# Reordering of the prologue: constant-term matmuls, second-part scale setup and input differences moved to other places and engines

A Trainium2 kernel in Tile, reviewed for correctness before it was run.

## The reference

~~~python
import numpy as np
import jax
import jax.numpy as jnp
def _softmax(x, axis=-1):
    return jax.nn.softmax(x, axis=axis)
def _gelu(x):
    return jax.nn.gelu(x, approximate=True)
def _silu(x):
    return jax.nn.silu(x)
def _sigmoid(x):
    return jax.nn.sigmoid(x)
def _layernorm(x, axis=-1, eps=1e-05):
    m = jnp.mean(x, axis=axis, keepdims=True)
    v = jnp.var(x, axis=axis, keepdims=True)
    return (x - m) / jnp.sqrt(v + eps)
def _scatter_add(tgt, idx, src, axis=0):
    return tgt.at[idx].add(src)
def _segment_sum(src, seg, n):
    return jax.ops.segment_sum(src, seg, n)
kernel_name = 'mk_cond_resid_d1_seqx_r4_586c96'
def setup_inputs(seed: int=0):
    np.random.seed(seed)
    _w = jnp.asarray
    def _rec_inputs():
        import jax
        import jax.numpy as jnp
        _rk = jax.random.key(seed)
        x = -0.0003929 + 0.9999 * jax.random.normal(jax.random.fold_in(_rk, 1), (128, 64, 1024), jnp.float32)
        _lenS = 64 - jax.random.randint(jax.random.fold_in(_rk, 7), (128,), 0, max(1, 64 // 4) + 1, jnp.int32)
        _lenS2 = 64 - jax.random.randint(jax.random.fold_in(_rk, 8), (128,), 0, max(1, 64 // 4) + 1, jnp.int32)
        cond_512 = 0.00782532 + 1.00527 * jax.random.normal(jax.random.fold_in(_rk, 11), (128, 128), jnp.float32)
        return (x, cond_512)
    x, cond_512 = _rec_inputs()
    def _L0_cond_setup():
        import jax, jax.numpy as jnp
        from jax import lax
        import numpy as np
        CIN, COUT, K, STYLE_DIM = (64, 64, 3, 128)
        N_LAYERS = 4
        TYPES = ('same', 'upsample', 'same', 'downsample')
        SCALE = 1.0 / float(np.sqrt(CIN * K ** 2))
        EPS = 1e-08
        _BK = np.array([1.0, 3.0, 3.0, 1.0], dtype=np.float32)
        BLUR_K = _BK / _BK.sum()
        def _blur(x, kern, pad):
            B, C, _ = x.shape
            xp = jnp.pad(x, ((0, 0), (0, 0), (pad[0], pad[1])))
            w = jnp.broadcast_to(kern.astype(x.dtype)[None, None, :], (C, 1, kern.shape[0]))
            return lax.conv_general_dilated(xp, w, (1,), 'VALID', feature_group_count=C, dimension_numbers=('NCH', 'OIH', 'NCH'))
        def _conv_same(x, w):
            p = (K - 1) // 2
            return lax.conv_general_dilated(x[None], w, (1,), [(p, p)], dimension_numbers=('NCH', 'OIH', 'NCH'))[0]
        def _conv_down(x, w):
            return lax.conv_general_dilated(x[None], w, (2,), 'VALID', dimension_numbers=('NCH', 'OIH', 'NCH'))[0]
        def _conv_up(x, w_t):
            return lax.conv_transpose(x[None], w_t, (2,), 'VALID', dimension_numbers=('NCH', 'IOH', 'NCH'), transpose_kernel=True)[0]
        def _layer(x, style, w, b, mw, mb, typ):
            s = style @ mw.T + mb
            weight = SCALE * w * s[:, None, :, None]
            demod = lax.rsqrt(jnp.sum(weight * weight, axis=(2, 3)) + EPS)
            weight = weight * demod[:, :, None, None]
            blur_k = jnp.asarray(BLUR_K)
            if typ == 'same':
                out = jax.vmap(_conv_same)(x, weight) + b[None, :, None]
            elif typ == 'upsample':
                out = jax.vmap(_conv_up)(x, weight.transpose(0, 2, 1, 3)) + b[None, :, None]
                out = _blur(out, 2.0 * blur_k, (1, 1))
            elif typ == 'downsample':
                xb = _blur(x, blur_k, (2, 2))
                out = jax.vmap(_conv_down)(xb, weight) + b[None, :, None]
            else:
                raise NotImplementedError(typ)
            return out
        key = jax.random.key(seed)
        ks = jax.random.split(key, 6)
        B, L = (16, 1024)
        return {'x': jax.random.normal(ks[0], (B, CIN, L), dtype=jnp.float32), 'style': jax.random.normal(ks[1], (B, STYLE_DIM), dtype=jnp.float32), 'weights': jax.random.normal(ks[2], (N_LAYERS, COUT, CIN, K), dtype=jnp.float32), 'biases': jax.random.normal(ks[3], (N_LAYERS, COUT), dtype=jnp.float32) * 0.1, 'mod_w': jax.random.normal(ks[4], (N_LAYERS, CIN, STYLE_DIM), dtype=jnp.float32) / np.sqrt(STYLE_DIM), 'mod_b': 1.0 + 0.1 * jax.random.normal(ks[5], (N_LAYERS, CIN), dtype=jnp.float32)}
    _L0_cond_all = _L0_cond_setup()
    _L0_cond_in = {k: v for k, v in _L0_cond_all.items() if k in ('weights', 'biases', 'mod_w', 'mod_b')}
    del _L0_cond_all
    return {'x': x, 'cond_512': cond_512, 'L0_cond_weights': _L0_cond_in['weights'], 'L0_cond_biases': _L0_cond_in['biases'], 'L0_cond_mod_w': _L0_cond_in['mod_w'], 'L0_cond_mod_b': _L0_cond_in['mod_b']}
def reference(x, cond_512, L0_cond_weights, L0_cond_biases, L0_cond_mod_w, L0_cond_mod_b):
    import jax
    import jax.numpy as jnp
    def _L0_cond_ref(x, style, weights, biases, mod_w, mod_b):
        import jax, jax.numpy as jnp
        from jax import lax
        import numpy as np
        CIN, COUT, K, STYLE_DIM = (64, 64, 3, 128)
        N_LAYERS = 4
        TYPES = ('same', 'upsample', 'same', 'downsample')
        SCALE = 1.0 / float(np.sqrt(CIN * K ** 2))
        EPS = 1e-08
        _BK = np.array([1.0, 3.0, 3.0, 1.0], dtype=np.float32)
        BLUR_K = _BK / _BK.sum()
        def _blur(x, kern, pad):
            B, C, _ = x.shape
            xp = jnp.pad(x, ((0, 0), (0, 0), (pad[0], pad[1])))
            w = jnp.broadcast_to(kern.astype(x.dtype)[None, None, :], (C, 1, kern.shape[0]))
            return lax.conv_general_dilated(xp, w, (1,), 'VALID', feature_group_count=C, dimension_numbers=('NCH', 'OIH', 'NCH'))
        def _conv_same(x, w):
            p = (K - 1) // 2
            return lax.conv_general_dilated(x[None], w, (1,), [(p, p)], dimension_numbers=('NCH', 'OIH', 'NCH'))[0]
        def _conv_down(x, w):
            return lax.conv_general_dilated(x[None], w, (2,), 'VALID', dimension_numbers=('NCH', 'OIH', 'NCH'))[0]
        def _conv_up(x, w_t):
            return lax.conv_transpose(x[None], w_t, (2,), 'VALID', dimension_numbers=('NCH', 'IOH', 'NCH'), transpose_kernel=True)[0]
        def _layer(x, style, w, b, mw, mb, typ):
            s = style @ mw.T + mb
            weight = SCALE * w * s[:, None, :, None]
            demod = lax.rsqrt(jnp.sum(weight * weight, axis=(2, 3)) + EPS)
            weight = weight * demod[:, :, None, None]
            blur_k = jnp.asarray(BLUR_K)
            if typ == 'same':
                out = jax.vmap(_conv_same)(x, weight) + b[None, :, None]
            elif typ == 'upsample':
                out = jax.vmap(_conv_up)(x, weight.transpose(0, 2, 1, 3)) + b[None, :, None]
                out = _blur(out, 2.0 * blur_k, (1, 1))
            elif typ == 'downsample':
                xb = _blur(x, blur_k, (2, 2))
                out = jax.vmap(_conv_down)(xb, weight) + b[None, :, None]
            else:
                raise NotImplementedError(typ)
            return out
        out = x
        for i, typ in enumerate(TYPES):
            out = _layer(out, style, weights[i], biases[i], mod_w[i], mod_b[i], typ)
        return out
    x = x + _L0_cond_ref(x, cond_512, L0_cond_weights, L0_cond_biases, L0_cond_mod_w, L0_cond_mod_b)
    return x
_drawn_inputs = setup_inputs
def setup_inputs(seed=0):
    import zlib
    import numpy as np
    out = dict(_drawn_inputs(seed))
    spreads = {}
    factors = {}
    for name, (base, spread) in spreads.items():
        noise = np.random.default_rng([zlib.crc32(name.encode()), seed]).standard_normal(out[name].shape)
        drawn = base * np.exp(spread * noise) if base else spread * noise
        out[name] = jnp.asarray(drawn.astype(out[name].dtype))
    for name, factor in factors.items():
        out[name] = (out[name] * factor).astype(out[name].dtype)
    return out
~~~

## The kernel before

This version passed the check below.

~~~python
from contextlib import ExitStack
import concourse.bass as bass
import concourse.tile as tile
from concourse import mybir
from concourse._compat import with_exitstack
F32 = mybir.dt.float32
AF = mybir.ActivationFunctionType
ALU = mybir.AluOpType
PSUM = bass.MemoryType.PSUM
NL = 4
C = 64
K = 3
EPS = 1e-8
SCALE = 1.0 / float((C * K**2) ** 0.5)
BLUR2 = [x / 32.0 for x in (1.0, 6.0, 15.0, 20.0, 15.0, 6.0, 1.0)]
@with_exitstack
def kernel_body(
    ctx: ExitStack,
    tc: tile.TileContext,
    x: bass.AP,
    x_ends: bass.AP,
    params_s: bass.AP,
    params_io: bass.AP,
    params_oi: bass.AP,
    out: bass.AP,
):
    nc = tc.nc
    B, _, L = x.shape
    P = 128
    NP = B // 2
    NQ = B // 4
    H = L // 2
    HB = B // 2
    NT = 9
    T, Bo = slice(0, C), slice(C, P)
    HALF = (T, Bo)
    nc_v, nc_a, nc_g = nc.vector, nc.scalar, nc.gpsimd
    ctx.enter_context(tc.manual_schedule())
    const = ctx.enter_context(tc.tile_pool(name="const", bufs=1))
    setup = ctx.enter_context(tc.tile_pool(name="setup", bufs=2))
    wd_pool = ctx.enter_context(tc.tile_pool(name="wd_pool", bufs=4))
    s_pool = ctx.enter_context(tc.tile_pool(name="s_pool", bufs=4))
    r_pool = ctx.enter_context(tc.tile_pool(name="r_pool", bufs=4))
    wf_pool = ctx.enter_context(tc.tile_pool(name="wf_pool", bufs=3))
    tpool = ctx.enter_context(tc.tile_pool(name="tpool", bufs=4))
    mpool = ctx.enter_context(tc.tile_pool(name="mpool", bufs=2))
    gpool = ctx.enter_context(tc.tile_pool(name="gpool", bufs=2))
    opool = ctx.enter_context(tc.tile_pool(name="opool", bufs=4))
    ps_conv = ctx.enter_context(tc.tile_pool(name="ps_conv", bufs=2, space=PSUM))
    ps_w = ctx.enter_context(tc.tile_pool(name="ps_w", bufs=1, space=PSUM))
    ps_y = ctx.enter_context(tc.tile_pool(name="ps_y", bufs=1, space=PSUM))
    NM = NL * C
    par_s = const.tile([P, NM + B + 2 * NL], F32, name="par_s")
    par_io = const.tile([P, (NL + 1) * K * C], F32, name="par_io")
    par_oi = const.tile([P, NL * K * C + C], F32, name="par_oi")
    nc.sync.dma_start(par_s, params_s)
    nc.scalar.dma_start(par_io[T], params_io)
    nc.sync.dma_start(par_io[Bo], params_io)
    for rows in HALF:
        nc.sync.dma_start(par_oi[rows], params_oi)
    mwT = par_s[:, :NM].rearrange("s (l c) -> s l c", l=NL)
    styT = par_s[:, NM : NM + B]
    mb = par_s[:, NM + B : NM + B + NL]
    bb = par_s[:, NM + B + NL :]
    wio = par_io[:, : NL * K * C].rearrange("i (l k o) -> i l k o", l=NL, k=K)
    w1r = par_io[:, NL * K * C :].rearrange("i (k o) -> i k o", k=K)
    woi = par_oi[:, : NL * K * C].rearrange("o (l k i) -> o l k i", l=NL, k=K)
    idn = par_oi[:, NL * K * C :]
    NX = 6
    Xs = [const.tile([P, L + 4], F32, name=f"X{i}") for i in range(NX)]
    def load(p):
        if p < NP:
            src = x[2 * p : 2 * p + 2].rearrange("s c l -> (s c) l")
            nc.sync.dma_start(Xs[p % NX][:, 1 : L + 1], src)
    one = const.tile([P, 1], F32, name="one")
    eps = const.tile([P, 1], F32, name="eps")
    Z = const.tile([P, 512], F32, name="Z")
    E = const.tile([P, NT, C], F32, name="E")
    nc_v.memset(one, 1.0)
    nc_v.memset(Z, 0.0)
    nc_v.memset(E, 0.0)
    nc_v.memset(eps, EPS)
    nc_a.activation(one, one, AF.Sqrt)
    for X in Xs:
        nc_g.memset(X[:, 0:1], 0.0)
        nc_g.memset(X[:, L + 1 : L + 4], 0.0)
    for p in range(NX):
        load(p)
    Xe = const.tile([P, B, 8], F32, name="Xe")
    def unit(pool, name):
        if pool is ps_w:
            return [pool.tile([P, 512], F32, tag=f"u{r}", name=f"{name}_{r}") for r in range(2)]
        t = pool.tile([P, 2, 512], F32, tag="u", name=name)
        return [t[:, r, :] for r in range(2)]
    NB = 170
    Y = ps_y.tile([P, 2, 512], F32, name="Y")
    Yv = Y[:, :, : 2 * NB].rearrange("c s (i j) -> c s i j", i=2)
    def zeros_to_y(sets, n):
        for i in range(sets):
            rows = HALF[i % 2]
            for cols in HALF:
                nc.tensor.matmul(
                    Y[cols, i % 2, :n], Z[rows, :C], Z[rows, :n], start=True, stop=True
                )
    sc, ssq, var, dm, nw = (
        const.tile([P, NL, B], F32, name=n) for n in ("sc", "ssq", "var", "dm", "nw")
    )
    wsq = const.tile([P, NL, K, C], F32, name="wsq")
    q2 = const.tile([P, NL, C], F32, name="q2")
    mbs = const.tile([P, NL], F32, name="mbs")
    def by_layer(ps, bs):
        n = bs.stop - bs.start
        return ps[:, : NL * n].rearrange("c (l b) -> c l b", l=NL)
    def mod_matmul(bs, ps):
        for l in range(NL):
            for cols in HALF:
                nc.tensor.matmul(
                    by_layer(ps, bs)[cols, l], mwT[:, l], styT[:, bs], start=True, stop=True
                )
    def mod_scale(bs, src):
        m = mbs[:, :, None].to_broadcast([P, NL, bs.stop - bs.start])
        nc_v.scalar_tensor_tensor(
            sc[:, :, bs], by_layer(src, bs), SCALE, m, op0=ALU.mult, op1=ALU.add
        )
        nc_v.tensor_mul(ssq[:, :, bs], sc[:, :, bs], sc[:, :, bs])
    def var_matmul(bs, ps):
        for l in range(NL):
            for cols in HALF:
                nc.tensor.matmul(
                    by_layer(ps, bs)[cols, l], q2[T, l, :], ssq[T, l, bs], start=True, stop=True
                )
    def var_root(bs, src):
        nc_a.activation(nw[:, :, bs], by_layer(src, bs), AF.Sqrt, bias=eps)
        nc_v.tensor_scalar(var[:, :, bs], by_layer(src, bs), EPS, None, op0=ALU.add)
    def var_inverse(bs, ls=slice(0, NL)):
        nc_v.reciprocal(dm[:, ls, bs], nw[:, ls, bs])
    d2 = const.tile([P, 16], F32, name="d2")
    n2 = const.tile([P, 16], F32, name="n2")
    def newton(v, y, n):
        nc_v.tensor_mul(n, y, v)
        nc_v.scalar_tensor_tensor(n, n, -0.5, y, op0=ALU.mult, op1=ALU.mult)
        nc_v.scalar_tensor_tensor(y, n, 1.5, y, op0=ALU.add, op1=ALU.mult)
    def first_inverse(bs):
        nc_v.reciprocal(d2, nw[:, 2, bs])
        newton(var[:, 2, bs], d2, n2)
    def var_newton(bs):
        newton(var[:, :, bs], dm[:, :, bs], nw[:, :, bs])
    ALT, ODD, DOWN = slice(0, 4, 2), slice(1, 4, 2), (slice(3, 4), slice(1, 2))
    tA, tB, tC, t0, t02, t3 = (
        const.tile([P, NQ, 2], F32, name=n) for n in ("tA", "tB", "tC", "t0", "t02", "t3")
    )
    def table(eng, t, bs, upper, lower, src, mul):
        qs = slice(bs.start // 4, bs.stop // 4)
        for rows, sel in ((T, upper), (Bo, lower)):
            sel = sel if isinstance(sel, tuple) else (sel,)
            n = 2 // len(sel)
            for i, s in enumerate(sel):
                v = src.rearrange("c (q s) -> c q s", s=4)[rows, :, s]
                dst = t[rows, qs, n * i : n * (i + 1)]
                if isinstance(mul, float):
                    eng.tensor_scalar_mul(dst, v, mul)
                else:
                    m = mul.rearrange("c (q s) -> c q s", s=4)[rows, :, s]
                    eng.tensor_mul(dst, v, m)
    def table_A(bs, d):
        table(nc_v, tA, bs, slice(0, 4, 3), slice(1, 3), sc[:, 3, bs], d)
    def tables_s(bs):
        table(nc_g, tB, bs, ALT, DOWN, sc[:, 2, bs], sc[:, 1, bs])
        table(nc_g, t0, bs, ALT, ODD, sc[:, 0, bs], 1.0)
        table(nc_g, t02, bs, ALT, ODD, sc[:, 0, bs], 2.0)
    def tables_d(bs):
        first, last = slice(0, 2), slice(2, 4)
        table(nc_g, tC, bs, first, last, dm[:, 1, bs], dm[:, 0, bs])
        table(nc_g, t3, bs, ALT, ODD, dm[:, 3, bs], var[:, 3, bs])
    def tables(bs):
        table_A(bs, dm[:, 2, bs])
        tables_s(bs)
        tables_d(bs)
    def blur(i, j):
        for b in range(i, j):
            dst = E[:, b : b + K, :]
            nc_v.scalar_tensor_tensor(dst, w1r, BLUR2[b], dst, op0=ALU.mult, op1=ALU.add)
    w3 = wio[:, 3]
    Wq = {}
    chain = {}
    def scaled_copy(eng, dst, src, f):
        if eng is nc_a:
            nc_a.activation(dst, src, AF.Copy, scale=f)
        else:
            eng.tensor_scalar(dst, src, f, None, op0=ALU.mult)
    def scale3(q, engs=(nc_a, nc_a)):
        wd = []
        for j in range(2):
            t = wd_pool.tile([P, K * C], F32, tag="wd", name=f"wd{q}_{j}")
            scaled_copy(
                engs[j], t, w3.rearrange("c k o -> c (k o)"), tA[:, q, j : j + 1]
            )
            wd.append(t)
        chain[q] = wd
    def stage1(q, pool=None, engs=(nc_a, nc_a), between=None):
        wd = chain[q]
        ps = unit(pool or ps_w, f"psS{q}")
        for k in range(K):
            for r, rows in enumerate(HALF):
                for c, cols in enumerate(HALF):
                    src = wd[c if r == 0 else 1 - c]
                    nc.tensor.matmul(
                        ps[r][cols, k * C : (k + K) * C],
                        woi[rows, 2, k, :],
                        src[rows, :],
                        start=(k == 0),
                        stop=(k == K - 1),
                        skip_group_check=True,
                    )
        if between:
            between()
        st = []
        for r in range(2):
            t = s_pool.tile([P, 5, C], F32, tag="S", name=f"S{q}_{r}")
            scaled_copy(
                engs[r], t.rearrange("c a o -> c (a o)"), ps[r][:, : 5 * C], tB[:, q, r : r + 1]
            )
            st.append(t)
        chain[q] = st
        return ps
    def stage2(q, pool=None, engs=(nc_a, nc_a), between=None):
        st = chain[q]
        ps = unit(pool or ps_w, f"psR{q}")
        for n, e in enumerate((-2, -1, 0, 1, 2, 3, 4, 5, 6)):
            if e % 2 == 0:
                a, lo, m = slice(0, 5, 2), e // 2 + 1, 3
            else:
                a, lo, m = slice(1, 4, 2), (e + 3) // 2, 2
            for r, rows in enumerate(HALF):
                for c, cols in enumerate(HALF):
                    src = st[c if r == 0 else 1 - c]
                    nc.tensor.matmul(
                        ps[r][cols, lo * C : (lo + m) * C],
                        E[rows, e + 2, :],
                        src[rows, a, :],
                        start=(n == 0),
                        stop=(n == 8),
                        skip_group_check=True,
                    )
        if between:
            between()
        rt = []
        for r in range(2):
            t = r_pool.tile([P, 7, C], F32, tag="R", name=f"R{q}_{r}")
            scaled_copy(
                engs[r], t.rearrange("c t o -> c (t o)"), ps[r][:, : 7 * C], tC[:, q, r : r + 1]
            )
            rt.append(t)
        chain[q] = rt
        return ps
    def stage3(q, part, pool=None, engs=(nc_a, nc_a)):
        rt = chain[q]
        ps = unit(pool or ps_w, f"psW{q}_{part}")
        if part == 0:
            Wq[q] = (
                wf_pool.tile([P, 2, NT, C], F32, tag="Wf", name=f"Wf{q}"),
                wf_pool.tile([P, 3, 2, K, C], F32, tag="H", name=f"H{q}"),
            )
        W = Wq[q][0]
        t_lo, t_hi = ((0, 5), (5, 9))[part]
        order = (0, 1, 2) if part == 0 else (2, 1, 0)
        for k in order:
            lo, hi = max(t_lo, k), min(t_hi, 7 + k)
            for r, rows in enumerate(HALF):
                for c, cols in enumerate(HALF):
                    nc.tensor.matmul(
                        ps[r][cols, (lo - t_lo) * C : (hi - t_lo) * C],
                        woi[rows, 0, k, :],
                        rt[c][rows, lo - k : hi - k, :],
                        start=(k == order[0]),
                        stop=(k == order[-1]),
                        skip_group_check=True,
                    )
        for r in range(2):
            one, two = t0[:, q, r : r + 1], t02[:, q, r : r + 1]
            p3 = ps[r][:, : 6 * C].rearrange("c (g t o) -> c g t o", g=2, t=K)
            if part == 0:
                w3_ = W[:, r, :6, :].rearrange("c (g t) o -> c g t o", t=K)
                scaled_copy(engs[r], w3_[:, :, :2], p3[:, :, :2], one)
                scaled_copy(engs[r], W[:, r, 2, :], ps[r][:, 2 * C : 3 * C], two)
            else:
                scaled_copy(engs[r], W[:, r, 5:9:3, :], p3[:, :, 0], two)
                scaled_copy(
                    engs[r],
                    W[:, r, 6:8, :].rearrange("c t o -> c (t o)"),
                    ps[r][:, C : 3 * C],
                    one,
                )
        return ps
    def residual(q):
        W = Wq[q][0]
        for r in range(2):
            v = W[:, r, 4, :]
            nc_v.scalar_tensor_tensor(v, idn, t3[:, q, r : r + 1], v, op0=ALU.mult, op1=ALU.add)
    def combine(q):
        W, H_ = Wq[q]
        chain.pop(q)
        a, b, c = (W[:, :, i::K, :] for i in range(K))
        h1, h2, h3 = (H_[:, i] for i in range(3))
        nc_v.scalar_tensor_tensor(h2, c, 0.5, a, op0=ALU.mult, op1=ALU.add)
        nc_v.tensor_add(h1, h2, b)
        nc_v.scalar_tensor_tensor(h3, c, 1.5, h2, op0=ALU.mult, op1=ALU.add)
        nc_v.tensor_sub(h2, h2, b)
        nc_v.scalar_tensor_tensor(h3, b, 2.0, h3, op0=ALU.mult, op1=ALU.add)
    NJ = 2 * NB + 2
    HO = 3 * NB
    Ts = {}
    Gs = {}
    part = {}
    SLOT = {0: 0, 4: 1, 1: 2, 2: 3, 3: 4}
    def at(buf, i):
        return buf[:, i : i + 3 * NJ - 2 : 3]
    def pre1(p):
        if p >= NP:
            return
        X = Xs[p % NX]
        Ts[p] = t = tpool.tile([P, 5, NJ], F32, tag="T", name=f"T{p}")
        Gs[p] = g = gpool.tile([P, 3 * NJ + 1], F32, tag="G", name=f"G{p}")
        n = 3 * NJ + 1
        nc_v.scalar_tensor_tensor(
            g, X[:, 1 : n + 1], 0.5, X[:, :n], op0=ALU.mult, op1=ALU.subtract
        )
        nc_g.tensor_add(t[:, 2], at(g, 2), at(g, 1))
        nc_g.tensor_sub(t[:, 3], at(g, 2), at(g, 1))
    def pre2a(p):
        if p < NP:
            X, t = Xs[p % NX], Ts[p]
            nc_v.tensor_sub(t[:, 4], at(X, 3), at(X, 1))
            load(p + NX)
    def pre2b(p):
        if p >= NP:
            return
        t, g = Ts[p], Gs.pop(p)
        def both(i):
            v = at(g, i)
            return bass.AP(v.tensor, v.offset, [list(v.ap[0]), [1, 2], [3, NJ]])
        nc_v.tensor_sub(t[:, 0:2], both(2), both(0))
    def pre2(p):
        pre2a(p)
        pre2b(p)
    def product(p, m, ps):
        W, H_ = Wq[p // 2]
        r0 = p % 2
        for g in range(3):
            for s, rows in enumerate(HALF):
                for h, cols in enumerate(HALF):
                    if m in (0, 4):
                        w = W[rows, r0, K * g + m // 2, :]
                    else:
                        w = H_[rows, m - 1, r0, g, :]
                    j = NB * h + g
                    nc.tensor.matmul(
                        ps[cols, s, :],
                        w,
                        Ts[p][rows, SLOT[m], j : j + NB],
                        start=(g == 0 and m not in (0, 4)),
                        stop=(g == 2),
                        skip_group_check=True,
                    )
    def m_tile(tag, p, shape=(2, NB)):
        return mpool.tile([P, *shape], F32, tag=tag, name=f"{tag}_{p}")
    def convA12(p):
        if p >= NP:
            return
        ps = ps_conv.tile([P, 2, 512], F32, tag="u", name=f"psA{p}")
        m = [ps[:, :, i * NB : (i + 1) * NB] for i in range(3)]
        product(p, 1, m[0])
        product(p, 2, m[1])
        part[p] = m
    def convA3(p):
        if p >= NP:
            return
        m = part[p]
        product(p, 3, m[2])
        m1 = m_tile("m1", p)
        m3 = m_tile("m3", p, (2, 2, NB))
        nc_a.activation(m1, m[0], AF.Copy, scale=-1.0)
        nc_a.activation(m3[:, :, 0, :], m[2], AF.Copy, scale=1.0 / 6.0)
        nc_a.activation(m3[:, :, 1, :], m[2], AF.Copy, scale=4.0 / 6.0)
        part[p] = (m1, m[1], m3)
    def seed1(p):
        if p >= NP:
            return
        m1, m2, m3 = part.pop(p)
        u, v = m_tile("u", p), m_tile("v", p)
        nc_v.scalar_tensor_tensor(u, m2, -1.0 / 3.0, m1, op0=ALU.mult, op1=ALU.add)
        nc_v.scalar_tensor_tensor(v, m2, 1.0 / 3.0, m1, op0=ALU.mult, op1=ALU.add)
        part[p] = m3, u, v
    y1s = {}
    def seed2(p):
        if p >= NP:
            return
        m3, u, v = part.pop(p)
        y1s[p] = y1 = m_tile("y1", p)
        nc_v.tensor_add(Yv, u[:, :, None, :].to_broadcast([P, 2, 2, NB]), m3)
        nc_v.scalar_tensor_tensor(y1, m3[:, :, 0, :], 2.0, v, op0=ALU.mult, op1=ALU.add)
    def seed(p):
        seed1(p)
        seed2(p)
    os = {}
    def convB(p, between=None):
        product(p, 0, Yv[:, :, 0, :])
        if between:
            between()
        product(p, 4, Yv[:, :, 1, :])
        Ts.pop(p)
        os[p] = opool.tile([P, 2, HO], F32, tag="o", name=f"o{p}")
    def output(p, s):
        b = 2 * p + s
        o = os[p][:, s, :].rearrange("c (j i) -> c i j", i=3)
        for dst, src in ((o[:, 0::2], Yv[:, s]), (o[:, 1], y1s[p][:, s])):
            nc_a.activation(
                dst, src, AF.Identity, bias=oc[:, b : b + 1], scale=dm[:, 3, b : b + 1]
            )
    def store_row(p):
        o = os.pop(p)
        for h, rows in enumerate(HALF):
            n = min(HO, L - 6 - HO * h)
            dst = out[2 * p : 2 * p + 2, :, 3 + HO * h : 3 + HO * h + n]
            nc.sync.dma_start(dst.rearrange("s c l -> c s l"), o[rows, :, :n])
    raw = [const.tile([P, 2, 512], F32, name=f"raw{i}") for i in range(2)]
    turn = [0]
    def slot(matmuls, *ns):
        ps = unit(ps_w, "psE")
        matmuls(ps)
        turn[0] ^= 1
        r = raw[turn[0]]
        for i, n in enumerate(ns):
            nc_a.copy(r[:, i, :n], ps[i][:, :n])
    def last(i, n, j):
        return raw[turn[0]][:, i, : n * j].rearrange("c (b j) -> c b j", j=j)
    a1, b1s, c0f, c2f, Da, oc = (
        const.tile([P, B], F32, name=n) for n in ("a1", "b1s", "c0f", "c2f", "Da", "oc")
    )
    wsum = const.tile([P, 3, C], F32, name="wsum")
    cc = [const.tile([P, B], F32, name=f"cc{l}") for l in range(2)]
    def weight_sums():
        for i, w in enumerate((woi[:, 1], wio[:, 2], wio[:, 3])):
            nc_g.tensor_add(wsum[:, i, :], w[:, 0, :], w[:, 1, :])
            nc_g.tensor_add(wsum[:, i, :], wsum[:, i, :], w[:, 2, :])
    def vectors(bs, eng=nc_v):
        n = bs.stop - bs.start
        eng.tensor_mul(a1[:, bs], sc[:, 2, bs], sc[:, 1, bs])
        eng.tensor_mul(Da[:, bs], sc[:, 3, bs], dm[:, 2, bs])
        eng.tensor_mul(c0f[:, bs], dm[:, 1, bs], bb[:, 0:1].to_broadcast([P, n]))
        eng.tensor_mul(b1s[:, bs], sc[:, 2, bs], bb[:, 1:2].to_broadcast([P, n]))
        eng.tensor_mul(c2f[:, bs], sc[:, 3, bs], bb[:, 2:3].to_broadcast([P, n]))
    def const_matmul(l, bs, ps):
        src = c0f if l == 0 else cc[l - 1]
        for cols in HALF:
            nc.tensor.matmul(
                ps[cols, : bs.stop - bs.start], wsum[T, l, :], src[T, bs], start=True, stop=True
            )
    def const_rest(l, bs, src):
        src = src[:, : bs.stop - bs.start]
        if l == 2:
            nc_v.tensor_mul(oc[:, bs], src, dm[:, 3, bs])
            nc_v.tensor_scalar(oc[:, bs], oc[:, bs], bb[:, 3:4], None, op0=ALU.add)
        else:
            add, f = ((b1s, 2.0), (c2f, 1.0))[l]
            nc_v.tensor_mul(cc[l][:, bs], src, (a1, Da)[l][:, bs])
            nc_v.scalar_tensor_tensor(
                cc[l][:, bs], add[:, bs], f, cc[l][:, bs], op0=ALU.mult, op1=ALU.add
            )
    Xm = const.tile([P, B, 8], F32, name="Xm")
    Xs0 = [Xm[:, :HB], Xm[:, HB:]]
    a0, c0, a2, c2 = (const.tile([P, HB], F32, name=n) for n in ("a0", "c0", "a2", "c2"))
    g1 = const.tile([P, 6, C], F32, name="g1")
    g3 = const.tile([P, 6, C], F32, name="g3")
    Ye = [const.tile([P, HB, 8], F32, name=f"Ye{s}") for s in range(2)]
    Ue = [const.tile([P, HB, 11], F32, name=f"Ue{s}") for s in range(2)]
    Ve = [const.tile([P, HB, 12], F32, name=f"Ve{s}") for s in range(2)]
    Oe = const.tile([P, B, 3], F32, name="Oe")
    def zeros():
        for t in Ye:
            nc_g.memset(t[:, :, 0:1], 0.0)
            nc_g.memset(t[:, :, 7:8], 0.0)
        for t in Ue:
            nc_g.memset(t[:, :, 0:1], 0.0)
            nc_g.memset(t[:, :, 10:11], 0.0)
        for t in Ve:
            nc_g.memset(t[:, :, 0:2], 0.0)
            nc_g.memset(t[:, :, 10:12], 0.0)
        nc_g.memset(g1, 0.0)
        nc_g.memset(g3, 0.0)
    def spread(t, n):
        return t[:, :, None].to_broadcast([P, t.shape[1], n])
    def blurred(g, src, k1, k3):
        for b, f in enumerate((k1, k3, k3, k1)):
            dst = g[:, b : b + K, :]
            nc_v.scalar_tensor_tensor(dst, src, f, dst, op0=ALU.mult, op1=ALU.add)
    def setup0():
        nc_v.tensor_tensor(Xm, Xe, spread(sc[:, 0, :], 8), op=ALU.mult)
        for rows, bs in ((T, slice(0, HB)), (Bo, slice(HB, B))):
            nc_v.tensor_mul(a0[rows], dm[rows, 1, bs], dm[rows, 0, bs])
            nc_v.tensor_copy(c0[rows], c0f[rows, bs])
    def setup1():
        blurred(g1, woi[:, 1], 0.25, 0.75)
    def setup2():
        blurred(g3, wio[:, 3], 0.125, 0.375)
        for rows, bs in ((T, slice(0, HB)), (Bo, slice(HB, B))):
            nc_v.tensor_copy(a2[rows], Da[rows, bs])
            nc_v.tensor_copy(c2[rows], c2f[rows, bs])
    def ends_matmul(ps, n, taps, weight, moving):
        for i in range(taps):
            for r, rows in enumerate(HALF):
                for c, cols in enumerate(HALF):
                    nc.tensor.matmul(
                        ps[r][cols, : HB * n].rearrange("c (b j) -> c b j", j=n),
                        weight(i, r, c)[rows],
                        moving(i, r, c)[rows],
                        start=(i == 0),
                        stop=(i == taps - 1),
                    )
    def ends0(ps):
        ends_matmul(
            ps, 6, K, lambda i, r, c: wio[:, 0, i, :], lambda i, r, c: Xs0[c][:, :, i : i + 6]
        )
    def scaled(dst, s, n, a, c):
        nc_v.tensor_tensor(dst, last(s, HB, n), spread(a, n), op=ALU.mult)
        nc_v.tensor_tensor(dst, dst, spread(c, n), op=ALU.add)
    def rest0(s):
        scaled(Ye[s][:, :, 1:7], s, 6, a0, c0)
    def ends1(part):
        n = 5 - part
        def weight(i, r, c):
            return g1[:, 2 * i + (part if c == 0 else 1 - part), :]
        def moving(i, r, c):
            col = 2 - i + (c + part if c else 0)
            return Ye[c][:, :, col : col + n]
        return lambda ps: ends_matmul(ps, n, K, weight, moving)
    def rest1(part):
        n = 5 - part
        for h in range(2):
            bs = slice(h * HB, (h + 1) * HB)
            dst = Ue[h][:, :, 1 + part : 10 : 2]
            nc_v.tensor_tensor(dst, last(h, HB, n), spread(a1[:, bs], n), op=ALU.mult)
    def rest1_bias(h):
        bs = slice(h * HB, (h + 1) * HB)
        dst = Ue[h][:, :, 1:10]
        nc_v.scalar_tensor_tensor(
            dst, spread(b1s[:, bs], 9), 2.0, dst, op0=ALU.mult, op1=ALU.add
        )
        for rows, col in ((T, 1), (Bo, 9)):
            dst = Ue[h][rows, :, col]
            nc_v.scalar_tensor_tensor(
                dst, b1s[rows, bs], -0.25, dst, op0=ALU.mult, op1=ALU.add
            )
    def ends2(ps):
        ends_matmul(
            ps,
            8,
            K,
            lambda i, r, c: wio[:, 2, i, :],
            lambda i, r, c: Ue[c][:, :, i + r : i + r + 8],
        )
    def rest2(s):
        scaled(Ve[s][:, :, 2:10], s, 8, a2, c2)
    def ends3(ps):
        ends_matmul(
            ps,
            3,
            6,
            lambda i, r, c: g3[:, i, :],
            lambda i, r, c: Ve[c][:, :, i + 2 * c : i + 2 * c + 5 : 2],
        )
    def rest3():
        for h in range(2):
            bs = slice(h * HB, (h + 1) * HB)
            nc_v.tensor_tensor(Oe[:, bs], last(h, HB, 3), spread(dm[:, 3, bs], 3), op=ALU.mult)
    def rest3_bias():
        for rows, xs in ((T, slice(1, 4)), (Bo, slice(4, 7))):
            nc_v.scalar_tensor_tensor(
                Oe[rows], Oe[rows], bb[rows, 3:4], Xe[rows, :, xs], op0=ALU.add, op1=ALU.add
            )
    def store(i, of):
        bs = slice(i * (B // of), (i + 1) * (B // of))
        for rows, ls in ((T, slice(0, 3)), (Bo, slice(L - 3, L))):
            nc.sync.dma_start(out[bs, :, ls].rearrange("b c j -> c b j"), Oe[rows, bs])
    PART = slice(0, 16), slice(16, 32), slice(32, B)
    def constant(l, ps):
        ps = ps[1][:, 512 - 32 :]
        const_matmul(l, PART[0], ps)
        return lambda: const_rest(l, PART[0], ps)
    pm = [unit(ps_conv, f"psM{i}") for i in range(2)]
    BOTH = nc_a, nc_v
    zeros_to_y(2, 512)
    nc_v.tensor_scalar_mul(mbs, mb, SCALE)
    mod_matmul(PART[0], pm[0][0])
    nc_a.activation(wsq[T, :2], wio[T, :2], AF.Square)
    nc_v.tensor_mul(wsq[T, 2:], wio[T, 2:], wio[T, 2:])
    zeros_to_y(4, 256)
    mod_scale(PART[0], pm[0][0])
    nc_v.tensor_add(q2[T], wsq[T, :, 0, :], wsq[T, :, 1, :])
    nc_v.tensor_add(q2[T], q2[T], wsq[T, :, 2, :])
    tables_s(PART[0])
    var_matmul(PART[0], pm[0][1])
    blur(0, 1)
    var_root(PART[0], pm[0][1])
    zeros_to_y(4, 256)
    weight_sums()
    first_inverse(PART[0])
    table_A(PART[0], d2)
    scale3(0, BOTH)
    scale3(1)
    blur(1, 7)
    stage1(0, None, BOTH)
    mod_matmul(PART[1], pm[1][0])
    zeros_to_y(1, 256)
    var_inverse(PART[0])
    var_newton(PART[0])
    tables_d(PART[0])
    vectors(PART[0], nc_g)
    def meanwhile():
        pre1(0)
        pre2a(0)
        mod_scale(PART[1], pm[1][0])
        var_matmul(PART[1], pm[1][1])
    stage2(0, None, BOTH, meanwhile)
    zeros_to_y(2, 512)
    pre1(1)
    stage3(0, 0, None, BOTH)
    scale3(2)
    add0 = constant(0, stage1(1, ps_conv))
    pre2a(1)
    var_root(PART[1], pm[1][1])
    add0()
    stage3(0, 1, None, BOTH)
    add1 = constant(1, stage1(2, ps_conv))
    residual(0)
    combine(0)
    add1()
    ps = stage2(1, ps_conv)
    pre2b(0)
    pre2b(1)
    convA12(0)
    convA3(0)
    stage3(1, 0)
    add2 = constant(2, ps)
    scale3(3)
    pre1(2)
    seed(0)
    add2()
    convA12(1)
    stage3(1, 1)
    convA3(1)
    var_inverse(PART[1])
    var_newton(PART[1])
    tables(PART[1])
    vectors(PART[1], nc_g)
    residual(1)
    combine(1)
    pre2(2)
    pre1(3)
    nc.sync.dma_start(Xe, x_ends)
    zeros()
    REST = PART[2]
    n, n1 = (bs.stop - bs.start for bs in (REST, PART[1]))
    def scales_and_constant(matmul, l):
        def f(ps):
            matmul(REST, ps[0])
            const_matmul(l, PART[1], ps[1])
        return f
    def const1(l):
        const_rest(l, PART[1], raw[turn[0]][:, 1, :])
    SLOTS = {
        0: (scales_and_constant(mod_matmul, 0), NL * n, n1),
        1: (scales_and_constant(var_matmul, 1), NL * n, n1),
        2: (lambda ps: const_matmul(2, PART[1], ps[0]), n1),
        5: (lambda ps: const_matmul(0, REST, ps[0]), n),
        6: (lambda ps: const_matmul(1, REST, ps[0]), n),
        7: (lambda ps: const_matmul(2, REST, ps[0]), n),
        8: (ends0, HB * 6, HB * 6),
        10: (ends1(0), HB * 5, HB * 5),
        11: (ends1(1), HB * 4, HB * 4),
        14: (ends2, HB * 8, HB * 8),
        16: (ends3, HB * 3, HB * 3),
    }
    def after(side):
        return raw[turn[0]][:, side, :]
    EXTRA = {
        (0, 1): lambda: (mod_scale(REST, after(0)), const1(0)),
        (1, 1): lambda: (var_root(REST, after(0)), const1(1)),
        (2, 0): lambda: var_inverse(REST, slice(0, 2)),
        (2, 1): lambda: (const_rest(2, PART[1], after(0)), var_inverse(REST, slice(2, 4))),
        (3, 0): lambda: var_newton(REST),
        (3, 1): lambda: (tables(REST), vectors(REST, nc_g)),
        (4, 1): setup0,
        (5, 1): lambda: const_rest(0, REST, after(0)),
        (6, 0): setup1,
        (6, 1): lambda: const_rest(1, REST, after(0)),
        (7, 0): setup2,
        (7, 1): lambda: const_rest(2, REST, after(0)),
        (8, 1): lambda: rest0(0),
        (9, 0): lambda: rest0(1),
        (10, 1): lambda: rest1(0),
        (11, 1): lambda: rest1(1),
        (12, 1): lambda: rest1_bias(0),
        (13, 0): lambda: rest1_bias(1),
        (14, 1): lambda: rest2(0),
        (15, 0): lambda: rest2(1),
        (16, 1): rest3,
        (17, 0): rest3_bias,
    }
    ENDS = 32
    def stores(q, half):
        for i in range(half, ENDS, 2):
            if 17 + i * 14 // ENDS == q:
                store(i, ENDS)
    for q in range(NQ):
        p = 2 * q
        c, s = q + 2, q + 3
        if c < NQ:
            stage2(c)
        convB(p)
        output(p, 0)
        if c < NQ:
            stage3(c, 0)
        output(p, 1)
        store_row(p)
        convA12(p + 2)
        seed1(p + 1)
        pre2(p + 3)
        seed2(p + 1)
        if c < NQ:
            stage3(c, 1)
        convA3(p + 2)
        if c < NQ:
            residual(c)
            combine(c)
        EXTRA.get((q, 0), lambda: None)()
        stores(q, 0)
        side = SLOTS.get(q)
        convB(p + 1, (lambda: slot(*side)) if side else None)
        output(p + 1, 0)
        output(p + 1, 1)
        store_row(p + 1)
        pre1(p + 4)
        seed(p + 2)
        pre2(p + 4)
        if s < NQ:
            stage1(s)
        if s + 1 < NQ:
            scale3(s + 1)
        EXTRA.get((q, 1), lambda: None)()
        stores(q, 1)
        pre1(p + 5)
        convA12(p + 3)
        convA3(p + 3)
def kernel(x, cond_512, L0_cond_weights, L0_cond_biases, L0_cond_mod_w, L0_cond_mod_b):
    import numpy as np
    import concourse.bacc as bacc
    from concourse.bass_utils import run_bass_kernel_spmd
    x, cond, wts, bs, mw, mb = (
        np.asarray(a)
        for a in (x, cond_512, L0_cond_weights, L0_cond_biases, L0_cond_mod_w, L0_cond_mod_b)
    )
    L = x.shape[2]
    zero = np.zeros_like(x[:, :, :1])
    ends = np.stack(
        [np.concatenate(e, 2) for e in ((zero, x[:, :, :7]), (x[:, :, L - 7 :], zero))]
    )
    twice = lambda a: np.concatenate([a, a], 0)
    flat = lambda a: a.reshape(C, -1)
    mod = mw.transpose(2, 0, 1)
    ins = {
        "x": x,
        "x_ends": ends.transpose(0, 2, 1, 3).reshape(2 * C, -1, 8),
        "params_s": np.concatenate(
            [
                mod.reshape(mod.shape[0], -1),
                cond.T,
                twice(mb.T),
                twice(bs.T),
            ],
            1,
        ),
        "params_io": np.concatenate(
            [
                flat(wts.transpose(2, 0, 3, 1)),
                flat(wts[1].transpose(1, 2, 0)[:, ::-1]),
            ],
            1,
        ),
        "params_oi": np.concatenate(
            [flat(wts.transpose(1, 0, 3, 2)), np.eye(C, dtype=np.float32)], 1
        ),
    }
    nc = bacc.Bacc("TRN2", target_bir_lowering=False, num_devices=1)
    arrays, args = {}, []
    for name, a in ins.items():
        a = np.ascontiguousarray(a)
        arrays[f"in_{name}"] = a
        args.append(
            nc.dram_tensor(f"in_{name}", a.shape, mybir.dt.from_np(a.dtype), kind="ExternalInput").ap()
        )
    args.append(nc.dram_tensor("out_0", x.shape, F32, kind="ExternalOutput").ap())
    with tile.TileContext(nc) as tc:
        kernel_body(tc, *args)
    r = run_bass_kernel_spmd(nc, [arrays], core_ids=[0])
    return r.results[0]["out_0"]
~~~

## The change

The change shortens the stretch before the steady loop. The small constant-term matmuls now issue inside `stage1`, between its matmuls and its evacuation, so TensorE does not wait for ScalarE's copies first, or between two convolution products. The inverse roots and tables of the first 16 samples come before the first weight stage. The variance of the second 16 samples is computed late, in a `ps_w` unit. The first three `pre2a` differences move from VectorE to GpSimd, and the filler matmuls into `Y` are redistributed.

~~~diff
--- before.py
+++ after.py
@@ -212,9 +212,9 @@
                         stop=(k == K - 1),
                         skip_group_check=True,
                     )
         if between:
-            between()
+            between(ps)
         st = []
         for r in range(2):
             t = s_pool.tile([P, 5, C], F32, tag="S", name=f"S{q}_{r}")
             scaled_copy(
@@ -242,9 +242,9 @@
                         stop=(n == 8),
                         skip_group_check=True,
                     )
         if between:
-            between()
+            between(ps)
         rt = []
         for r in range(2):
             t = r_pool.tile([P, 7, C], F32, tag="R", name=f"R{q}_{r}")
             scaled_copy(
@@ -326,12 +326,12 @@
             g, X[:, 1 : n + 1], 0.5, X[:, :n], op0=ALU.mult, op1=ALU.subtract
         )
         nc_g.tensor_add(t[:, 2], at(g, 2), at(g, 1))
         nc_g.tensor_sub(t[:, 3], at(g, 2), at(g, 1))
-    def pre2a(p):
+    def pre2a(p, eng=nc_v):
         if p < NP:
             X, t = Xs[p % NX], Ts[p]
-            nc_v.tensor_sub(t[:, 4], at(X, 3), at(X, 1))
+            eng.tensor_sub(t[:, 4], at(X, 3), at(X, 1))
             load(p + NX)
     def pre2b(p):
         if p >= NP:
             return
@@ -582,12 +582,12 @@
         bs = slice(i * (B // of), (i + 1) * (B // of))
         for rows, ls in ((T, slice(0, 3)), (Bo, slice(L - 3, L))):
             nc.sync.dma_start(out[bs, :, ls].rearrange("b c j -> c b j"), Oe[rows, bs])
     PART = slice(0, 16), slice(16, 32), slice(32, B)
-    def constant(l, ps):
-        ps = ps[1][:, 512 - 32 :]
-        const_matmul(l, PART[0], ps)
-        return lambda: const_rest(l, PART[0], ps)
+    def constant(l):
+        return lambda ps: const_matmul(l, PART[0], ps[0][:, 512 - 32 :])
+    def constant_rest(l, ps):
+        const_rest(l, PART[0], ps[0][:, 512 - 32 :])
     pm = [unit(ps_conv, f"psM{i}") for i in range(2)]
     BOTH = nc_a, nc_v
     zeros_to_y(2, 512)
     nc_v.tensor_scalar_mul(mbs, mb, SCALE)
@@ -601,62 +601,64 @@
     tables_s(PART[0])
     var_matmul(PART[0], pm[0][1])
     blur(0, 1)
     var_root(PART[0], pm[0][1])
-    zeros_to_y(4, 256)
+    zeros_to_y(6, 256)
     weight_sums()
     first_inverse(PART[0])
     table_A(PART[0], d2)
     scale3(0, BOTH)
     scale3(1)
-    blur(1, 7)
-    stage1(0, None, BOTH)
-    mod_matmul(PART[1], pm[1][0])
-    zeros_to_y(1, 256)
+    blur(1, 3)
     var_inverse(PART[0])
     var_newton(PART[0])
     tables_d(PART[0])
     vectors(PART[0], nc_g)
-    def meanwhile():
-        pre1(0)
-        pre2a(0)
-        mod_scale(PART[1], pm[1][0])
-        var_matmul(PART[1], pm[1][1])
-    stage2(0, None, BOTH, meanwhile)
+    stage1(0, None, BOTH)
+    zeros_to_y(2, 256)
+    blur(3, 7)
+    pre1(0)
+    stage2(0, None, BOTH)
+    pre2a(0, nc_g)
+    mod_matmul(PART[1], pm[1][0])
     zeros_to_y(2, 512)
     pre1(1)
     stage3(0, 0, None, BOTH)
+    pre2a(1, nc_g)
     scale3(2)
-    add0 = constant(0, stage1(1, ps_conv))
-    pre2a(1)
-    var_root(PART[1], pm[1][1])
-    add0()
+    ps1 = stage1(1, ps_conv, between=constant(0))
+    mod_scale(PART[1], pm[1][0])
+    constant_rest(0, ps1)
     stage3(0, 1, None, BOTH)
-    add1 = constant(1, stage1(2, ps_conv))
+    ps2 = stage1(2, ps_conv, between=constant(1))
     residual(0)
     combine(0)
-    add1()
-    ps = stage2(1, ps_conv)
+    constant_rest(1, ps2)
+    ps1 = stage2(1, ps_conv)
     pre2b(0)
+    convA12(0)
+    constant(2)(ps1)
+    convA3(0)
     pre2b(1)
-    convA12(0)
-    convA3(0)
+    constant_rest(2, ps1)
     stage3(1, 0)
-    add2 = constant(2, ps)
     scale3(3)
     pre1(2)
+    pre2a(2, nc_g)
     seed(0)
-    add2()
     convA12(1)
     stage3(1, 1)
+    residual(1)
+    combine(1)
     convA3(1)
+    ps = unit(ps_w, "psV")[0]
+    var_matmul(PART[1], ps)
+    var_root(PART[1], ps)
     var_inverse(PART[1])
     var_newton(PART[1])
     tables(PART[1])
     vectors(PART[1], nc_g)
-    residual(1)
-    combine(1)
-    pre2(2)
+    pre2b(2)
     pre1(3)
     nc.sync.dma_start(Xe, x_ends)
     zeros()
     REST = PART[2]
~~~

## The check

The check is the build for the chip, then a run in the instruction-level simulator with its race detector on. The run must end, and the outputs must be finite and agree with the reference within bounds. The ways it can end:

A. it passes
B. a data race: two accesses to the same memory (SBUF, PSUM or DRAM) that nothing orders, a PSUM bank conflict among them
C. a semaphore race: a wait that different increments can meet, or an increment or clear that is not ordered with a wait and can change what the wait sees
D. deadlock or hang: instructions wait on each other for ever, whether the build finds the cycle, the simulator stops, or the run times out
E. NaN or inf turns up in an output or on the way
F. wrong values: finite, but they differ from the reference by more than the check allows
G. a read of memory that was never written or still holds another tile's data, or an access out of bounds
H. the build refuses the kernel: no space, an operand or instruction that the hardware rules do not allow, or a check of the builder such as low-precision accumulation
I. the chip stops the program with an error

## The review, before the run

`manual_schedule()` keeps each engine in program order. The risks are therefore slot order, PSUM banks shared by engines, and values used before they are produced.

**ps_conv slots (tag `u`, two buffers).** First writes run psM0, psM1, psS1, psS2, psR1, psA0, psA1.
- psS1 replaces psM0, whose last reader is `var_root(PART[0], ...)`.
- psS2 replaces psM1, last read by `mod_scale(PART[1], pm[1][0])`. That call is above `stage1(2, ...)`.
- psR1 replaces psS1, last read by `constant_rest(0, ps1)` before `ps1` is rebound.
- psA0 replaces psS2, last read by `constant_rest(1, ps2)`, which comes earlier.
- psA1 replaces psR1. `constant_rest(2, ps1)` precedes `convA12(1)`.

No old tile is touched after its successor's first write, so no slot cycle appears.

**ps_w.** `unit(ps_w, "psV")[0]` follows `stage3(1, 1)`, and the next user is `stage2(2)` in the loop. Its second tile is never written. `slot` already does that for q = 2, 5, 6 and 7.

**Constant columns in bank 0.** Columns 480..495 are clear of the 320 used by `stage1` and the 448 used by `stage2`. `const_matmul` has `start=True`, which clears written-bits over the bank but not data. The stage group has stopped, so nothing accumulates there afterwards. `convA12`/`convA3` already read columns whose bits a later start cleared.

The move to `ps[0]` keeps the writer on row half `T`, the row tile that filled that bank. Without an evacuation in between, bank 1 would have mixed row tiles.

**Readers of that bank.** ScalarE reads columns 0..319 and VectorE reads 480..495, both after TensorE. The old order chained them through the TensorE write; the new one does not. Safety rests on Tile's same-bank tracking. Two sites in the passing version have the same shape: `var_root` reads one bank from both engines, and `seed1` reads `m[1]` while ScalarE reads `m[2]`. This spot deserves the least trust.

**Written-bits of Y.** `convB` accumulates onto the VectorE seed with no start, so every bit must be set. The last filler is still `zeros_to_y(2, 512)`, covering both banks, both column halves and all 512 columns. It precedes `seed(0)`, and the 256-column fillers come before it.

**Production before use.**
- `vectors(PART[0], nc_g)` and `weight_sums()` precede `constant(0)`.
- `cc[0]` is written before `stage1(2)`, and `cc[1]` before `constant(2)(ps1)`.
- `blur(0,1)`, `blur(1,3)` and `blur(3,7)` cover all seven steps before `stage2(0)`.
- `tables_d(PART[0])` precedes the use of `tC` in `stage2(0)`.
- `first_inverse` reads `nw` before `var_newton` overwrites it.
- `mod_scale(PART[1])` writes `ssq` before the late `var_matmul`. `tables(PART[1])` still precedes `scale3(4)`.

**Input differences on GpSimd.** `pre2a` touches SBUF only and uses strided operands like those in `pre1`. `load(p + NX)` follows it and now waits on VectorE (`pre1`) and GpSimd; both reads are tracked. `pre2a(0)`, `pre2a(1)` and `pre2a(2)` each follow their `pre1`, and `t[:, 4]` is ready before `convA3`. `pre2b(0)` precedes `pre1(2)` and `pre2b(1)` precedes `pre1(3)`, so `gpool`'s two buffers suffice.

**Other pools.** `scale3(2)` follows `stage1(0)`, and `scale3(3)` follows `stage1(1)`. Four `wd` buffers are enough. `combine(1)` works on `Wq[1]`, while `convA12(1)` and `convA3(1)` use `Wq[0]`.

**Signatures.** Only `stage1` and `stage2` now call `between(ps)`. `convB` still calls `between()` with its argument-free lambda. No reference to `add0`, `add1`, `add2` or `meanwhile` remains.

**Reads of unwritten memory.** `const_matmul` and `var_matmul` write both column halves, so all 128 partitions that are read have been written. `pm[1][1]` is no longer read.

**Numerics.** The arithmetic is the same, only moved.

Chances: A 92%, B 3%, C 0.5%, D 1.5%, E 0.3%, F 1%, G 0.7%, H 0.8%, I 0.2%.
Forecast: A.

## The result

The version passed the check. It also gave the right result on a Trainium2 chip.

## An earlier try

An earlier version of this change failed with a data race:

~~~text
PsumBankConflict: PSUM bank conflict (core 0): PE WRITE(psS1_392) and the earlier PE WRITE(psS1_392) both use PSUM bank 1, partitions 0-31, and nothing orders them: the earlier instruction is PE instruction #127 and engine PE is only synchronized with PE instructions through #92. PSUM collision: two Tensor Engine matmuls from different row tiles (stationary operands at SBUF partitions 64 and 0, tiling mode 64x64) write the same PSUM bank quadrant (partitions 0-63 and 0-63) without ordering. The PE array runs different row tiles of one tiling mode concurrently; on trn2 this is NRT error 1004 (PSUM_COLLISION) at 4 or more fp32 columns per matmul and silently wrong sums at 1-2 columns. Order the two with a semaphore wait, or put them on different banks. (neuron-cc's scheduler fences such pairs, in a pass concourse does not run; Tile serializes the accesses to each PSUM bank.)
Prior Instruction I-403 :  PE Matmult out=[dt.float32@psS1_392_set+640:[[1024, 64], [1, 192]]] in=[dt.float32@wd1_1_257_set+12288:[[192, 64], [1, 192]], dt.float32@par_oi_98_set+53760:[[832, 64], [1, 64]]] start_tensor_calc=False stop_tensor_calc=True tile_size=(64, 64) tile_position=(64, 0) 
[cut]
~~~

From that version to this one:

~~~diff
--- before.py
+++ after.py
@@ -584,9 +584,9 @@
             nc.sync.dma_start(out[bs, :, ls].rearrange("b c j -> c b j"), Oe[rows, bs])
     PART = slice(0, 16), slice(16, 32), slice(32, B)
     def constant(l):
-        return lambda ps: const_matmul(l, PART[0], ps[1][:, 512 - 32 :])
+        return lambda ps: const_matmul(l, PART[0], ps[0][:, 512 - 32 :])
     def constant_rest(l, ps):
-        const_rest(l, PART[0], ps[1][:, 512 - 32 :])
+        const_rest(l, PART[0], ps[0][:, 512 - 32 :])
     pm = [unit(ps_conv, f"psM{i}") for i in range(2)]
     BOTH = nc_a, nc_v
     zeros_to_y(2, 512)
~~~

## Why

**Row tile and bank of the constant matmul.** This place decides, because the earlier try failed here. In `stage1` the row half picks the bank: `ps[r][cols, k * C : (k + K) * C]` with `woi[rows, 2, k, :]`. Half `T` fills bank 0 and half `Bo` fills bank 1. `const_matmul` always takes its operands from `T`: `wsum[T, l, :], src[T, bs]`.

The tool's earlier instruction can be placed exactly. `psS1` at offset 640 is 512 + 128, so bank 1 from column 128, which is `k` = 2. Its weight offset 53760 is 64 · 832 + 512: partition 64, layer 2, `k` = 2. With `wd1_1` this is `stage1(1)`, `r` = 1, `c` = 0. The later instruction is cut. In that unit only `constant(0)` writes bank 1 from partition 0.

In the version before the change, `constant(0, stage1(1, ps_conv))` ran after the copies out of PSUM. The constant matmul had to wait for ScalarE's read of the bank, and that read had waited for the stage matmuls. Moving the call into `between(ps)` removed that detour. With `ps[1]`, only program order on TensorE was left, and the detector did not accept it. The one edit, `ps[0][:, 512 - 32 :]`, puts the writer in the bank its own row tile filled. `constant(1)` has the same shape. `constant(2)(ps1)` comes after `stage2`'s copies.

**Written-bits in bank 0.** The constant matmul has `start=True`, which clears the bank's bits. `between` stands after the whole `k` loop, so no partial sum is open. Inside the loop it would have let the next `k` overwrite sums instead of adding (not run). Columns 480..495 lie beyond the 320 and 448 in use, so no data is overwritten.

**Two readers of bank 0.** ScalarE reads the stage columns and VectorE reads 480..495. For `constant(0)` and `constant(1)` no data dependence orders these two reads. The tool message says "Tile serializes the accesses to each PSUM bank", and the pass agrees with that between engines. The earlier try shows that this did not order the two TensorE writes. Whether the detector would report two unordered reads is not shown.

**Bits of `Y`.** `convB` adds to the seed without a start. The last filler is `zeros_to_y(2, 512)`, so all 340 used columns have their bits set. Had a 256-column filler come last, columns 256..339 would have been clear and the first product there would have overwritten the seed (not run).

**Slots.** `ps_conv` has two buffers, first written in the order psM0, psM1, psS1, psS2, psR1, psA0, psA1. Each tile's last reader stands before the tile two places later is first written: `mod_scale(PART[1], pm[1][0])` before `stage1(2, ...)`, and `constant_rest(2, ps1)` before `convA12(1)`. Left in `pm[1][1]`, the late `var_matmul` would have used psM1 after psS2 needed its slot. The new unit `psV` avoids that.

**Values in time.** `vectors(PART[0], nc_g)` precedes `constant(0)`, each `constant_rest` precedes the next `constant`, and `pre2a(0, nc_g)` precedes `convA3(0)`, the first user of `t[:, 4]`.

The runs do not show how much margin each of the other places has. Only the bank choice was tried both ways.

## On a chip

The result states that this version also gave the right result on a Trainium2 chip, so little is left open beyond other timings. The Trainium skill's "PSUM — Partial Sum Buffer" says that ScalarE and VectorE reads of one bank and quadrant also collide, so the two readers of bank 0 must stay ordered on every run. The earlier try is not shown on a chip; by the tool message its 16-column constant matmul would fall in the error 1004 range.

## The review in hindsight

The forecast was right. The step that decided it was "The move to `ps[0]` keeps the writer on row half `T`, the row tile that filled that bank. Without an evacuation in between, bank 1 would have mixed row tiles." The earlier try failed on exactly that pair, and the review reached it from the row operands and the bank index alone.

It gave the least trust to the ScalarE and VectorE readers. The runs do not show that ranking to be wrong; they show that at the bank choice one index decides between pass and race. It let those readers, which are on different engines, rest on "Tile's same-bank tracking". The earlier try shows that a same-bank pair on one engine can stay unordered, so that argument does not carry over to two TensorE writes. The matching sites in the passing version, which it cited, are the better support.

It did not separate `constant(2)`, which follows the copies, from `constant(0)` and `constant(1)`, which do not. It also left `s_pool` uncounted: `stage1(2)` needs the tiles of quad 0 back, and `stage2(0)` stands earlier, so four buffers are enough.

## What to carry to other kernels

When a matmul is moved ahead of the copy that empties its PSUM bank, check which SBUF partitions its operands start at and which row tiles have written that bank since TensorE last waited for a reader of it. Program order on TensorE does not order two row tiles of one tiling mode on one bank and quadrant. Here the version before the change ordered the pair through a reader that had itself waited for the first write, and the passing version avoids the pair by keeping one row tile in the bank. A shortcut that removes a cross-engine wait may also remove the only thing that ordered two instructions of one engine.
